# A change to a kernel

A Trainium2 kernel in raw Bass. Each change is traced through the code before it is run; then its result is given, and at the end why.

## The kernel

This version passes the check below. Parts that the changes do not touch are left out, as marked.

~~~python
from contextlib import ExitStack
import concourse.bass as bass
from concourse import mybir
F32 = mybir.dt.float32
I32 = mybir.dt.int32
# ... lines 6 to 11 stand in the diff
MASKED = -1e30
LOWEST = -3.4e38
BANK = 512
def wait(eng, sem, value):
    if not isinstance(value, int) or value > 0:
        eng.wait_ge(sem, value)
def xattn_moe(nc, x, ctx_rows, ctx_cols, mask, wq, wk_t, wv, bq, bk, bv, norm_scale, w_router_t,
              w_up_t, w_down_t, out):
    B, SQ, D = x.shape
    SK = ctx_rows.shape[1]
    E, _, H2 = w_up_t.shape
    H = H2 // 2
    QT = SQ // P
    UNITS = B * QT
    TOK = B * SQ
    KT = -(-SK // P)
    TAIL = SK - (KT - 1) * P
# ... lines 29 to 43 stand in the diff
        def sb(name, shape, dt=F32):
            return st.enter_context(nc.sbuf_tensor(name, shape, dt))
        def sem(name):
            return st.enter_context(nc.semaphore(name))
        wq_sb = sb("wq_sb", [P, D])
        wkt_sb = sb("wkt_sb", [P, D])
        wv_sb = sb("wv_sb", [P, D])
        wr_sb = sb("wr_sb", [P, E])
        wup_sb = sb("wup_sb", [P, E, H2])
        wdn_sb = sb("wdn_sb", [P, E, HC, D])
        bq_col = sb("bq_col", [P, 1])
        bk_col = sb("bk_col", [P, 1])
        bv_rows = sb("bv_rows", [P, D])
        norm_rows = sb("norm_rows", [P, D])
        ident = sb("ident", [P, P])
        spare = sb("spare", [P, 1])
        minus_half = sb("minus_half", [P, QT])
        iota_i = sb("iota_i", [P, E], I32)
        iota_f = sb("iota_f", [P, E])
        x_in = sb("x_in", [P, 2, QT, D])
        xn1 = sb("xn1", [P, 2, QT, D])
        ctx_sb = sb("ctx_sb", [P, 2, KT, D])
        ctxt_sb = sb("ctxt_sb", [P, 2, SK])
        mask_i = sb("mask_i", [B, SK], I32)
# ... lines 68 to 72 left out
        qbk = sb("qbk", [P, 2, QT])
        st1 = sb("st1", [P, QT, 6])
        mv1 = sb("mv1", [P, QT, 2])
        ve1 = sb("ve1", [P, QT])
        rstd1 = sb("rstd1", [P, QT])
# ... lines 78 to 86 left out
        x1 = sb("x1", [P, RING, D])
# ... lines 88 to 91 left out
        rstd2 = sb("rstd2", [P, 1])
        y = sb("y", [P, 2, D])
        ysq = sb("ysq", [P, D])
# ... lines 95 to 100 stand in the diff
        top_f = sb("top_f", [P, 2, 2])
# ... lines 102 to 118 stand in the diff
        ps_o = ps[:, 6, :]
        ps_misc = ps[:, 7, :]
        s_consts = sem("consts_loaded")
        s_experts = sem("experts_loaded")
        s_mbias = [sem(f"mbias_loaded{j}") for j in range(2)]
        s_x = [sem(f"x_loaded{j}") for j in range(2)]
        s_ctx = [sem(f"ctx_loaded{j}") for j in range(2)]
        s_ctxt = [sem(f"ctxt_loaded{j}") for j in range(2)]
# ... lines 127 to 138 stand in the diff
        s_attn = sem("attn_ready")
        s_xt = sem("xt_ready")
        s_qt = sem("qt_ready")
# ... lines 142 to 148 stand in the diff
        s_ot = sem("o_t_ready")
        s_xtc = sem("xt_copied")
# ... lines 151 to 156 stand in the diff
        s_max2 = sem("max2_done")
        s_ebias = sem("ebias_ready")
        s_gtc = sem("gt_copied")
# ... lines 160 to 162 left out
        s_x1 = sem("x1_ready")
# ... lines 164 to 176 left out
        s_xn2 = sem("xn2_ready")
        s_lg = sem("logits_copied")
# ... lines 179 to 181 left out
        s_topf = sem("top_f_ready")
        s_den = sem("den_ready")
        s_w1 = sem("gate1_ready")
        s_w2 = sem("gate2_ready")
        s_hot = sem("hot_ready")
# ... lines 187 to 206 stand in the diff
                b = 2 * i + j
                wait(sp, s_xn1, b - 1)
                wait(sp, s_xb, b - 1)
                sp.dma_start(x_in[:, j], x_tiles[b]).then_inc(s_x[j], 16)
                wait(sp, s_scores, QT * (b - 1))
                sp.dma_start(ctxt_sb[:, j], ctx_cols[b]).then_inc(s_ctxt[j], 16)
                if isinstance(i, int) and b == 0:
                    sp.wait_ge(s_mstore, 16)
                wait(sp, s_max, QT * (b - 1))
                sp.dma_start(mbias[:, j], mbias_dram[b].partition_broadcast(P)).then_inc(s_mbias[j], 16)
                wait(sp, s_pv, QT * (b - 1))
                sp.dma_start(ctx_sb[:, j, 0:KT - 1],
                             ctx_rows[b][0:(KT - 1) * P].rearrange("(t p) d -> p t d", p=P)).then_inc(s_ctx[j], 16)
                sp.dma_start(ctx_sb[0:TAIL, j, KT - 1], ctx_rows[b][(KT - 1) * P:SK]).then_inc(s_ctx[j], 16)
            sp.dma_start(mask_i[:], mask).then_inc(s_mask, 16)
            for dst, src in ((wq_sb[:], wq), (wkt_sb[:], wk_t), (bq_col[:], bq), (bk_col[:], bk)):
                sp.dma_start(dst, src).then_inc(s_consts, 16)
            load(0, 0)
            for dst, src in ((wv_sb[:], wv), (wr_sb[:], w_router_t), (bv_rows[:], bv.partition_broadcast(P)),
                             (norm_rows[:], norm_scale.partition_broadcast(P))):
                sp.dma_start(dst, src).then_inc(s_consts, 16)
# ... lines 228 to 246 stand in the diff
                wait(pool, s_base, QT * (b - 1))
                wait(pool, s_xn2, QT * (b - 1))
                for t in range(QT):
                    last = pool.tensor_tensor(x1[:, 2 * j + t], x_in[:, j, t], bv_rows[:], ALU.add)
                last.then_inc(s_xb, 1)
            def rstd_of_x(i, j):
                pool.wait_ge(s_ve1, 2 * i + j + 1)
                wait(pool, s_xn1, 2 * i + j)
                pool.tensor_tensor(rstd1[:], ve1[:], minus_half[:], ALU.pow).then_inc(s_rs1, 1)
            def slot(i, k):
                u = 4 * i + k
                if is_unit(u - 1):
                    pool.wait_ge(s_ve2, u)
                    wait(pool, s_y, u - 1)
                    pool.tensor_tensor(rstd2[:], ve2[:], minus_half[:, 0:1], ALU.pow).then_inc(s_rs2, 1)
                    pool.wait_ge(s_ms, u)
# ... lines 263 to 285 stand in the diff
            act.dma_start(mbias_dram, mbias_rows[:]).then_inc(s_mstore, 16)
            act.wait_ge(s_consts, N_CONSTS)
            def prep_xt(i, j):
                b = 2 * i + j
                act.wait_ge(s_xt, b + 1)
                wait(act, s_qt, b)
                act.activation(xt_sb[:], ps_misc[:, 0:SQ], ACT.Copy).then_inc(s_xtc, 1)
            def prep_qt(i, j):
                b = 2 * i + j
                act.wait_ge(s_qt, b + 1)
                wait(act, s_gt, b)
                act.activation(qt_sb[:], ps_misc[:, 0:SQ], ACT.Identity, bias=bq_col[:]).then_inc(s_qtc, 1)
            def exp_unit(i, k):
                u = 4 * i + k
                act.wait_ge(s_ebias, u + 1)
                wait(act, s_turned, GROUPS * (u - 1))
                wait(act, s_rsum, u - 3)
                act.activation(probs[:, k % 2], scores[:, k % 2], ACT.Exp, bias=ebias[:, k:k + 1], scale=SCALE,
                               accum_out=esum[:, k:k + 1]).then_inc(s_exp, 1)
            def slot(i, k):
                u = 4 * i + k
                nxt = (i, k // 2 + 1) if k < 2 else (i + 1, 0)
                prep = k % 2 == 0 and is_unit(u + 2)
                if prep:
                    prep_xt(*nxt)
                if is_unit(u):
                    wait(act, s_pv, u - 1)
                    for g in range(GROUPS - 1):
                        if g == 2 and prep:
                            prep_qt(*nxt)
                        act.wait_ge(s_turned, GROUPS * u + g + 1)
                        act.activation(probs_t[:, k % 2, g * BANK:(g + 1) * BANK], ps_turn[:, g % 2],
                                       ACT.Copy).then_inc(s_pt_act, 1)
                if is_unit(u + 1):
                    exp_unit(*((i, k + 1) if k < 3 else (i + 1, 0)))
                if is_unit(u):
                    act.wait_ge(s_pv, u + 1)
                    wait(act, s_attn, u - 1)
                    act.activation(o_t[:, k % 2], ps_o[:, 0:P], ACT.Copy).then_inc(s_ot, 1)
                if is_unit(u - 3):
                    act.wait_ge(s_sd, u - 2)
                    wait(act, s_gates, u - 4)
# ... lines 328 to 352 stand in the diff
                dve.memset(spare[:, 0:1], 0.0)
            def ln1(i, j):
                b = 2 * i + j
                dve.wait_ge(s_x[j], 16 * (i + 1))
                for t in range(QT):
                    last = dve.bn_stats(st1[:, t], x_in[:, j, t])
                last.then_inc(s_st1, 1)
                dve.wait_ge(s_st1, b + 1)
                take_waits()
                for t in range(QT):
                    last = dve.bn_aggr(mv1[:, t], st1[:, t])
                last.then_inc(s_mv1, 1)
                dve.wait_ge(s_mv1, b + 1)
                dve.tensor_scalar(ve1[:], mv1[:, :, 1], LN_EPS, None, ALU.add).then_inc(s_ve1, 1)
                dve.wait_ge(s_rs1, b + 1)
                wait(dve, s_xt, b - 1)
                for t in range(QT):
                    last = dve.tensor_scalar(xn1[:, j, t], x_in[:, j, t], mv1[:, t, 0:1], rstd1[:, t:t + 1],
                                             ALU.subtract, ALU.mult)
                last.then_inc(s_xn1, 1)
            def prep_gt(i, j):
                b = 2 * i + j
                dve.wait_ge(s_gt, b + 1)
                wait(dve, s_scores, QT * (b - 1))
                dve.tensor_copy(gt_sb[:, j], ps_misc[:, 0:SQ]).then_inc(s_gtc, 1)
                wait(dve, s_ebias, QT * (b - 1))
                dve.tensor_copy(qbk[:, j], ps_misc[:, SQ:SQ + QT]).then_inc(s_qbk, 1)
            def maximum(i, k):
# ... lines 381 to 385 left out
                wait(dve, s_exp, u - 1)
                take_waits()
                dve.tensor_tensor_reduce(out=scores[:, k % 2], in0=ps_scores[:, 0:SK], in1=mbias[:, j], scale=1.0,
                                         scalar=LOWEST, op0=ALU.add, op1=ALU.max,
# ... lines 390 to 392 left out
                dve.tensor_scalar(smax2[:, k:k + 1], smax[:, k:k + 1], c, -SCALE, ALU.add, ALU.mult).then_inc(s_max2, 1)
                dve.wait_ge(s_max2, u + 1)
                dve.scalar_tensor_tensor(ebias[:, k:k + 1], c, SCALE, smax2[:, k:k + 1], ALU.mult,
                                         ALU.add).then_inc(s_ebias, 1)
            def post(i, k, kk):
# ... lines 398 to 400 left out
                dve.reciprocal(rsum[:, r:r + 1], esum[:, r:r + 1]).then_inc(s_rsum, 1)
# ... lines 402 to 404 left out
                dve.scalar_tensor_tensor(x1[:, r], ps_o[:, 0:D], rsum[:, r:r + 1], x1[:, r], ALU.mult,
                                         ALU.add).then_inc(s_x1, 1)
            def ln2(i, kk):
                u = 4 * i + kk
                r, q = kk % 4, kk % 2
                dve.wait_ge(s_x1, u + 1)
# ... lines 411 to 415 left out
                dve.tensor_scalar(ve2[:], mv2[:, 1:2], LN_EPS, None, ALU.add).then_inc(s_ve2, 1)
                dve.wait_ge(s_rs2, u + 1)
                wait(dve, s_base, u - 1)
                dve.tensor_scalar(y[:, q], x1[:, r], mv2[:, 0:1], rstd2[:], ALU.subtract, ALU.mult).then_inc(s_y, 1)
                dve.wait_ge(s_y, u + 1)
                dve.tensor_tensor_reduce(out=ysq[:], in0=y[:, q], in1=y[:, q], scale=1.0, scalar=0.0, op0=ALU.mult,
                                         op1=ALU.add, accum_out=ss[:]).then_inc(s_ss, 1)
                dve.wait_ge(s_ss, u + 1)
# ... lines 424 to 429 stand in the diff
                q = kk % 2
                dve.wait_ge(s_logits, u + 1)
                dve.tensor_copy(logits[:], ps_misc[:, 0:E]).then_inc(s_lg, 1)
                dve.wait_ge(s_lg, u + 1)
# ... lines 434 to 438 left out
                wait(dve, s_e2, u)
                dve.tensor_tensor(sdiff[:], top[:, 1:2], top[:, 0:1], ALU.subtract).then_inc(s_sd, 1)
                dve.wait_ge(s_topi, u + 1)
                dve.tensor_copy(top_f[:, q], top_i[:, 0:2]).then_inc(s_topf, 1)
            def gates(i, kk):
                u = 4 * i + kk
# ... lines 445 to 462 stand in the diff
                if is_unit(u - 1):
                    post(i, k - 1, k - 1)
                if is_unit(u - 3):
                    route(i, k - 3)
                if is_unit(u + 1):
                    maximum(*((i, k + 1) if k < 3 else (i + 1, 0)))
                if k % 2 == 0 and is_unit(u + 2):
                    prep_gt(*nxt)
                if is_unit(u):
                    dve.wait_ge(s_turned, GROUPS * (u + 1))
                    wait(dve, s_pv, u - 1)
                    dve.tensor_copy(probs_t[0:TAIL, k % 2, (KT - 1) * P:KT * P],
                                    ps_turn[0:TAIL, (GROUPS - 1) % 2, 0:P]).then_inc(s_pt_dve, 1)
                if is_unit(u - 1):
                    ln2(i, k - 1)
                if is_unit(u - 4):
                    gates(i, k - 4)
                if k % 2 == 1 and is_unit(u + 3):
                    ln1(i + 1, k // 2)
            dve.wait_ge(s_mask, 16)
            dve.tensor_scalar(mbias_rows[:], mask_i[:], 0, MASKED, ALU.is_equal, ALU.mult).then_inc(s_mrows, 1)
            dve.wait_ge(s_iota, 1)
            ln1(0, 0)
            prep_gt(0, 0)
# ... lines 487 to 529 stand in the diff
            pe.wait_ge(s_ident, 1)
            def prep_xt(i, j, routed):
                b = 2 * i + j
                pe.wait_ge(s_xn1, b + 1)
                wait(pe, s_lg, routed)
                wait(pe, s_qbk, b)
                for t in range(QT):
                    last = pe.transpose(ps_misc[:, t * P:(t + 1) * P], xn1[:, j, t], ident[:])
                last.then_inc(s_xt, 1)
            def prep_qt(i, j):
                b = 2 * i + j
                pe.wait_ge(s_xtc, b + 1)
                pe.matmul(ps_misc[:, 0:SQ], wq_sb[:], xt_sb[:], start=True, stop=True).then_inc(s_qt, 1)
            def prep_gt(i, j):
                b = 2 * i + j
                pe.wait_ge(s_qtc, b + 1)
                pe.matmul(ps_misc[:, 0:SQ], wkt_sb[:], qt_sb[:], start=True, stop=True)
                for t in range(QT):
                    last = pe.matmul(ps_misc[:, SQ + t:SQ + t + 1], qt_sb[:, t * P:(t + 1) * P], bk_col[:],
                                     start=True, stop=True)
                last.then_inc(s_gt, 1)
            def score(i, k):
# ... lines 552 to 555 left out
                wait(pe, s_max, u)
                for c in range(0, SK, BANK):
                    n = min(BANK, SK - c)
                    last = pe.matmul(ps_scores[:, c:c + n], gt_sb[:, j, (k % 2) * P:(k % 2 + 1) * P],
                                     ctxt_sb[:, j, c:c + n], start=True, stop=True)
                last.then_inc(s_scores, 1)
            def turn(i, k, g):
# ... lines 563 to 565 left out
                if g < 2:
                    wait(pe, *((s_pt_act, 3 * u) if g == 0 else (s_pt_dve, u)))
                else:
                    pe.wait_ge(s_pt_act, 3 * u + g - 1)
                for t in range(4 * g, min(4 * g + 4, KT)):
                    n = batch_part(t)
                    last = pe.transpose(ps_turn[0:n, g % 2, (t - 4 * g) * P:(t - 4 * g + 1) * P],
                                        probs[:, k % 2, t * P:t * P + n], ident[:])
                last.then_inc(s_turned, 1)
            def times_ctx(i, k, g):
                u = 4 * i + k
                j = k // 2
                if g == 0:
                    pe.wait_ge(s_ctx[j], 32 * (i + 1))
                    wait(pe, s_x1, u)
# ... lines 581 to 584 left out
                for t in range(4 * g, min(4 * g + 4, KT)):
                    n = batch_part(t)
                    last = pe.matmul(ps_o[:, 0:P], ctx_sb[0:n, j, t], probs_t[0:n, k % 2, t * P:(t + 1) * P],
                                     start=t == 0, stop=t == KT - 1)
                if g == GROUPS - 1:
                    last.then_inc(s_pv, 1)
            def slot(i, k):
                u = 4 * i + k
                nxt = (i, k // 2 + 1) if k < 2 else (i + 1, 0)
                prep = k % 2 == 0 and is_unit(u + 2)
                if is_unit(u + 1):
                    score(*((i, k + 1) if k < 3 else (i + 1, 0)))
                if is_unit(u - 1):
                    pe.wait_ge(s_ot, u)
                    pe.matmul(ps_o[:, 0:D], o_t[:, (k - 1) % 2], wv_sb[:], start=True, stop=True).then_inc(s_attn, 1)
                if is_unit(u - 3):
                    pe.wait_ge(s_rtc, u - 2)
                    pe.matmul(ps_misc[:, 0:E], xnt[:, (k - 3) % 2], wr_sb[:], start=True, stop=True).then_inc(s_logits, 1)
                if prep:
                    prep_xt(*nxt, u - 2)
                if is_unit(u):
                    turn(i, k, 0)
                    turn(i, k, 1)
                    times_ctx(i, k, 0)
                if prep:
                    prep_qt(*nxt)
                if is_unit(u):
                    turn(i, k, 2)
                    times_ctx(i, k, 1)
                if prep:
                    prep_gt(*nxt)
                if is_unit(u):
                    turn(i, k, 3)
                    times_ctx(i, k, 2)
                    times_ctx(i, k, 3)
                if is_unit(u - 2):
                    pe.wait_ge(s_xn2, u - 1)
                    wait(pe, s_lg, u - 2)
                    if prep:
                        pe.wait_ge(s_qbk, 2 * nxt[0] + nxt[1] + 1)
                    pe.transpose(ps_misc[:, 0:P], xn2[:, (k - 2) % 2], ident[:]).then_inc(s_rt, 1)
            prep_xt(0, 0, 0)
# ... lines 627 to 676 stand in the diff
    import concourse.bacc as bacc
    from concourse.bass_utils import run_bass_kernel_spmd
# ... lines 679 to 697 left out
    aps = [nc.dram_tensor(n, a.shape, mybir.dt.from_np(a.dtype), kind="ExternalInput").ap() for n, a in arrays.items()]
    out = nc.dram_tensor("out", arrays["x"].shape, F32, kind="ExternalOutput").ap()
# ... lines 700 to 702 left out
~~~

## The check

Each version is built for the chip and then run in the instruction-level simulator with its race detector on. The run must end, and the outputs must be finite and agree with the reference within bounds. A version can fail by a data race, a semaphore race, a deadlock, NaN or inf, wrong values, a read of memory that it has not written, or a refusal by the build. The simulator fills memory that was never written with NaN and refuses most reads of bytes that still belong to an earlier tile. The race detector takes semaphore waits and drains, with what follows from them, as order. Queue order serves between TensorE's matmuls and transposes, except in the row-tile case below; on another engine it does not order a compute instruction's write after an earlier compute instruction's read, whatever the distance. It also counts as data races, when nothing orders them, two engines on one PSUM bank and 32-partition quadrant, reads included; two matmuls from different row tiles of one tiling mode into one bank and quadrant; and two Pool instructions in which different Q7 cores both read or both write the same 16 partitions, the cores being counted from each operand's start partition. A wait on an engine's compute instruction covers its earlier compute instructions. Most reads of SBUF or PSUM bytes last written under another tensor's name are refused, padding included.

## Change 1, to the kernel above

~~~diff
--- before.py
+++ after.py
@@ -6,6 +6,7 @@
 U32 = mybir.dt.uint32
 ALU = mybir.AluOpType
 ACT = mybir.ActivationFunctionType
+AX = mybir.AxisListType
 P = 128
 LN_EPS = 1e-5
 RMS_EPS = 1e-6
@@ -29,15 +30,25 @@
     GROUPS = -(-KT // 4)
     HC = H // P
     SCALE = float(D) ** -0.5
-    GT = 4
-    NG = UNITS // GT
     assert D == P and QT == 2 and B % 2 == 0 and B >= 6 and GROUPS == 4 and TAIL < P and HC == 2 and E == 8
     PAIRS = B // 2
     RING = 4
+    TOP_K = 2
+    GROUPS_D = 2
+    GU = UNITS // GROUPS_D
+    GB = TOP_K * GU + E
+    NB = GROUPS_D * GB
+    CH = 4
+    SB = 2 * CH
+    GC = GB // CH
+    SPLIT = GU // 4 + 1
+    assert GB % SB == 0 and GU % 4 == 0 and 1 < SPLIT < PAIRS - 1
     def batch_part(t):
         return P if t < KT - 1 else TAIL
     x_tiles = x.rearrange("b (t p) d -> b p t d", p=P)
     out_tiles = out.rearrange("b (t p) d -> p (b t) d", p=P)
+    rows_in = [nc.dram_tensor(f"rows_in{g}", [GB * P, D], F32, kind="Internal").ap() for g in range(GROUPS_D)]
+    rows_out = [nc.dram_tensor(f"rows_out{g}", [GB * P, D], F32, kind="Internal").ap() for g in range(GROUPS_D)]
     mbias_dram = nc.dram_tensor("mbias_dram", [B, SK], F32, kind="Internal").ap()
     st = ExitStack()
     with st:
@@ -95,6 +106,7 @@
         ss = sb("ss", [P, 1])
         rrms = sb("rrms", [P, 1])
         xn2 = sb("xn2", [P, 2, D])
+        xnt = sb("xnt", [P, 2, P])
         logits = sb("logits", [P, E])
         top = sb("top", [P, 8])
         top_i = sb("top_i", [P, 8], U32)
@@ -102,17 +114,40 @@
         sdiff = sb("sdiff", [P, 1])
         e2 = sb("e2", [P, 2, 1])
         den = sb("den", [P, 1])
-        gate = sb("gate", [P, 2])
-        hot1 = sb("hot1", [P, E])
-        hot2 = sb("hot2", [P, E])
-        xnt = sb("xnt", [P, 2, P])
-        xnt_all = sb("xnt_all", [P, TOK])
-        gates_all = sb("gates_all", [P, UNITS, E])
+        hot = sb("hot", [P, TOP_K, UNITS, E])
+        gate_all = sb("gate_all", [P, UNITS, TOP_K])
+        xn2_all = sb("xn2_all", [P, UNITS, D])
         base_all = sb("base_all", [P, UNITS, D])
-        th = sb("th", [P, 2, BANK])
-        sg = sb("sg", [P, 2, BANK])
-        h_t = sb("h_t", [P, 2, HC, BANK])
-        acc = sb("acc", [P, 2, GT, D])
+        place = sb("place", [P, TOP_K, UNITS], I32)
+        ones = sb("ones", [P, P])
+        before = sb("before", [P, P])
+        zeros = sb("zeros", [P, D])
+        keep = sb("keep", [P, E, GU])
+        count_i = sb("count_i", [P, GB], I32)
+        count_f = sb("count_f", [P, GB])
+        rows128 = sb("rows128", [P, GU])
+        chosen = sb("chosen", [P, GU, E])
+        rank = sb("rank", [P, GU, E])
+        total = sb("total", [P, E, GU])
+        upto = sb("upto", [P, E, GU])
+        filled = sb("filled", [P, E, GU])
+        blocks = sb("blocks", [P, E])
+        blocks_end = sb("blocks_end", [P, E])
+        first = sb("first", [P, E, GU])
+        spot = sb("spot", [P, GU, E])
+        spot_k = sb("spot_k", [P, TOP_K, GU, E])
+        place_f = sb("place_f", [P, TOP_K, GU])
+        past = sb("past", [P, GB, E])
+        owner_f = sb("owner_f", [P, GB])
+        owner = sb("owner", [P, NB], I32)
+        blk_x = sb("blk_x", [P, 2, CH, D])
+        blk_xt = sb("blk_xt", [P, 2, P])
+        th = sb("th", [P, 2, H])
+        sg = sb("sg", [P, 2, H])
+        hid = sb("hid", [P, 2, H])
+        hid_t = sb("hid_t", [P, 2, HC * P])
+        blk_y = sb("blk_y", [P, 2, CH, D])
+        got = sb("got", [P, GU, TOP_K, D])
         ps = st.enter_context(nc.psum_tensor("ps", [P, 8, BANK], F32))
         ps_scores = ps[:, 0:4, :].rearrange("p a b -> p (a b)")
         ps_turn = ps[:, 4:6, :]
@@ -127,12 +162,19 @@
         s_mask = sem("mask_loaded")
         s_mrows = sem("mask_bias_made")
         s_mstore = sem("mask_bias_stored")
-        s_stored = [sem(f"stored{j}") for j in range(2)]
+        s_stored = sem("stored")
+        s_cleared = sem("rows_cleared")
+        s_blk = [sem(f"block_rows_loaded{j}") for j in range(2)]
+        s_ybuf = [sem(f"result_buffer_stored{j}") for j in range(2)]
+        s_scat = [sem(f"rows_scattered{g}") for g in range(GROUPS_D)]
+        s_got = [sem(f"rows_gathered{n}") for n in range(GU)]
         s_pool = sem("pool_consts_set")
         s_ident = sem("ident_ready")
         s_xb = sem("x_plus_bv_ready")
         s_base = sem("base_ready")
-        s_xnt = sem("xnt_kept")
+        s_keep = sem("xn2_kept")
+        s_zeros = sem("zeros_set")
+        s_tables = sem("dispatch_tables_set")
         s_scores = sem("scores_ready")
         s_turned = sem("probs_turned")
         s_pv = sem("pv_done")
@@ -142,7 +184,10 @@
         s_gt = sem("gt_ready")
         s_rt = sem("rt_ready")
         s_logits = sem("logits_ready")
+        s_rank = sem("rank_ready")
+        s_bxt = sem("block_turned")
         s_up = sem("up_ready")
+        s_ht = sem("hidden_turned")
         s_down = sem("down_ready")
         s_exp = sem("exp_done")
         s_pt_act = sem("probs_t_by_act")
@@ -151,6 +196,8 @@
         s_qtc = sem("qt_copied")
         s_rtc = sem("rt_copied")
         s_e2 = sem("e2_ready")
+        s_bxc = sem("block_turned_copied")
+        s_htc = sem("hidden_turned_copied")
         s_th = sem("tanh_ready")
         s_iota = sem("iota_ready")
         s_max = sem("max_done")
@@ -187,20 +234,45 @@
         s_gates = sem("gates_ready")
         s_sg = sem("sg_ready")
         s_h = sem("h_ready")
-        s_acc = sem("acc_ready")
+        s_y2 = sem("block_result_ready")
+        s_plan = sem("dispatch_step")
+        s_rankc = sem("rank_copied")
+        s_place = sem("places_ready")
+        PLAN_STEPS = 12
+        s_owner = sem("owners_ready")
+        s_part = sem("first_choice_added")
+        s_final = sem("result_ready")
         block = st.enter_context(nc.Block())
         def is_unit(u):
             return not isinstance(u, int) or 0 <= u < UNITS
-        def slots(eng, slot):
-            for k in range(2 * QT):
+        def slots(eng, slot, between):
+            for k in range(4):
                 slot(0, k)
-            with eng.Fori(1, PAIRS - 1) as i:
-                for k in range(2 * QT):
+            with eng.Fori(1, SPLIT) as i:
+                for k in range(4):
                     slot(i, k)
-            for k in range(2 * QT):
+            between()
+            with eng.Fori(SPLIT, PAIRS - 1) as i:
+                for k in range(4):
+                    slot(i, k)
+            for k in range(4):
                 slot(PAIRS - 1, k)
             for k in range(4):
                 slot(PAIRS, k)
+        def is_block(m):
+            return not isinstance(m, int) or 0 <= m < NB
+        def steps(eng, step):
+            for k in range(SB):
+                step(0, k)
+            with eng.Fori(1, NB // SB - 1) as i:
+                for k in range(SB):
+                    step(i, k)
+            for k in range(SB):
+                step(NB // SB - 1, k)
+            for k in range(2):
+                step(NB // SB, k)
+        def shift(i, k, d, n):
+            return (i, k + d) if 0 <= k + d < n else (i + (1 if d > 0 else -1), k + d - (n if d > 0 else -n))
         @block.sync
         def _(sp):
             def load(i, j, first=False):
@@ -228,19 +300,41 @@
             load(0, 1)
             sp.dma_start(wup_sb[:], w_up_t.rearrange("e d h -> d e h")).then_inc(s_experts, 16)
             sp.dma_start(wdn_sb[:], w_down_t.rearrange("e (c p) d -> p e c d", p=P)).then_inc(s_experts, 16)
+            sp.wait_ge(s_zeros, 1)
+            for g in range(GROUPS_D):
+                sp.dma_start(rows_in[g].rearrange("(n p) d -> p n d", p=P),
+                             zeros[:].unsqueeze(1).broadcast_to([P, GB, D])).then_inc(s_cleared, 16)
             with sp.Fori(1, PAIRS) as i:
                 load(i, 0)
                 load(i, 1)
+            in_chunks = [t.rearrange("(c t p) d -> c p t d", t=CH, p=P) for t in rows_in]
+            out_chunks = [t.rearrange("(c t p) d -> c p t d", t=CH, p=P) for t in rows_out]
+            GI = GC // 2
+            def load_chunk(g, i2, j):
+                wait(sp, s_bxt, CH * (g * GC + 2 * i2 + j - 1))
+                sp.dma_start(blk_x[:, j], in_chunks[g][2 * i2 + j]).then_inc(s_blk[j], 16)
+            def store_chunk(g, i2, j):
+                sp.wait_ge(s_y2, CH * (g * GC + 2 * i2 + j + 1))
+                sp.dma_start(out_chunks[g][2 * i2 + j], blk_y[:, j]).then_inc(s_ybuf[j], 16)
+            for g in range(GROUPS_D):
+                sp.wait_ge(s_scat[g], 16 * TOP_K * GU)
+                for j in range(2):
+                    if g:
+                        store_chunk(g - 1, GI - 1, j)
+                    load_chunk(g, 0, j)
+                with sp.Fori(0, GI - 1) as i2:
+                    for j in range(2):
+                        store_chunk(g, i2, j)
+                        load_chunk(g, i2 + 1, j)
+            for j in range(2):
+                store_chunk(GROUPS_D - 1, GI - 1, j)
+            for u in range(0, UNITS, 4):
+                sp.wait_ge(s_final, u + 4)
+                sp.dma_start(out_tiles[:, u:u + 4], base_all[:, u:u + 4]).then_inc(s_stored, 16)
+            sp.wait_ge(s_stored, 16 * UNITS // 4)
         N_CONSTS = 8 * 16
         @block.gpsimd
         def _(pool):
-            pool.memset(ident[:], 0.0).then_inc(s_pool, 1)
-            pool.memset(minus_half[:], -0.5).then_inc(s_pool, 1)
-            pool.iota(iota_i[:], pattern=[[1, E]], base=0, channel_multiplier=0).then_inc(s_pool, 1)
-            pool.wait_ge(s_pool, 3)
-            pool.affine_select(out=ident[:], in_=ident[:], compare_op=ALU.not_equal, fill=1.0, base=0,
-                               pattern=[[-1, P]], channel_multiplier=1).then_inc(s_ident, 1)
-            pool.tensor_copy(iota_f[:], iota_i[:]).then_inc(s_iota, 1)
             def make_xb(i, j):
                 b = 2 * i + j
                 pool.wait_ge(s_x[j], 16 * (i + 1))
@@ -263,23 +357,71 @@
                     wait(pool, s_xn2, u - 1)
                     pool.tensor_tensor(rrms[:], ms[:], minus_half[:, 0:1], ALU.pow).then_inc(s_rr, 1)
                     pool.wait_ge(s_y, u)
-                    pool.tensor_tensor(base_all[:, bass.ds(u - 1, 1)] if not isinstance(u, int) else base_all[:, u - 1:u],
+                    pool.tensor_tensor(base_all[:, bass.ds(u - 1, 1)],
                                        x1[:, (k - 1) % 4:(k - 1) % 4 + 1], y[:, (k - 1) % 2:(k - 1) % 2 + 1],
                                        ALU.add).then_inc(s_base, 1)
-                if is_unit(u - 3):
-                    pool.wait_ge(s_rtc, u - 2)
-                    pool.tensor_copy(xnt_all[:, bass.ds((u - 3) * P, P)], xnt[:, (k - 3) % 2]).then_inc(s_xnt, 1)
+                    pool.wait_ge(s_xn2, u)
+                    pool.tensor_copy(xn2_all[:, bass.ds(u - 1, 1)], xn2[:, (k - 1) % 2:(k - 1) % 2 + 1]).then_inc(s_keep, 1)
                 if k == 3 and is_unit(u + 1):
                     make_xb(i + 1, 0)
                 if k == 1 and is_unit(u):
                     make_xb(i, 1)
                 if k % 2 == 1 and is_unit(u + 3):
                     rstd_of_x(i + 1, k // 2)
+            def scatter(g, n):
+                u, c = g * GU + n // TOP_K, n % TOP_K
+                if n == 0:
+                    pool.wait_ge(s_cleared, 16 * GROUPS_D)
+                    pool.wait_ge(s_place, g + 1)
+                    pool.wait_ge(s_keep, GU * (g + 1))
+                pool.indirect_dma_start(rows_in[g], bass.IndirectOffsetOnAxis(ap=place[:, c, u:u + 1], axis=0),
+                                        xn2_all[:, u], None).then_inc(s_scat[g], 16)
+            pool.memset(zeros[:], 0.0).then_inc(s_zeros, 1)
+            pool.memset(ident[:], 0.0).then_inc(s_pool, 1)
+            pool.memset(minus_half[:], -0.5).then_inc(s_pool, 1)
+            pool.iota(iota_i[:], pattern=[[1, E]], base=0, channel_multiplier=0).then_inc(s_pool, 1)
+            pool.wait_ge(s_pool, 3)
+            pool.affine_select(out=ident[:], in_=ident[:], compare_op=ALU.not_equal, fill=1.0, base=0,
+                               pattern=[[-1, P]], channel_multiplier=1).then_inc(s_ident, 1)
+            pool.tensor_copy(iota_f[:], iota_i[:]).then_inc(s_iota, 1)
             rstd_of_x(0, 0)
             rstd_of_x(0, 1)
+            pool.memset(ones[:], 1.0).then_inc(s_tables, 1)
+            pool.memset(keep[:], 1.0).then_inc(s_tables, 1)
+            pool.iota(count_i[:], pattern=[[1, GB]], base=0, channel_multiplier=0).then_inc(s_tables, 1)
+            pool.wait_ge(s_tables, 3)
+            pool.memset(keep[:, :, 0:1], 0.0).then_inc(s_tables, 1)
+            pool.affine_select(out=before[:], in_=ones[:], compare_op=ALU.is_gt, fill=0.0, base=0,
+                               pattern=[[1, P]], channel_multiplier=-1).then_inc(s_tables, 1)
+            pool.tensor_copy(count_f[:], count_i[:]).then_inc(s_tables, 1)
+            pool.wait_ge(s_tables, 6)
+            pool.tensor_scalar(rows128[:], count_f[:, 0:GU], float(P), None, ALU.mult).then_inc(s_tables, 1)
             pool.wait_ge(s_consts, N_CONSTS)
             make_xb(0, 0)
-            slots(pool, slot)
+            for k in range(4):
+                slot(0, k)
+            with pool.Fori(1, SPLIT) as i:
+                for k in range(4):
+                    slot(i, k)
+            sent = 0
+            for i in range(SPLIT, PAIRS + 1):
+                for k in range(4):
+                    slot(i, k)
+                    for _ in range(min(3, TOP_K * GU - sent) if 4 * i + k > 4 * SPLIT else 0):
+                        scatter(0, sent)
+                        sent += 1
+            for n in range(TOP_K * GU):
+                scatter(1, n)
+            for u in range(UNITS):
+                g, n = u // GU, u % GU
+                if n == 0:
+                    for j in range(2):
+                        pool.wait_ge(s_ybuf[j], 16 * (g + 1) * GC // 2)
+                if g:
+                    pool.wait_ge(s_final, u - GU + 1)
+                for c in range(TOP_K):
+                    pool.indirect_dma_start(got[:, n, c], None, rows_out[g],
+                                            bass.IndirectOffsetOnAxis(ap=place[:, c, u:u + 1], axis=0)).then_inc(s_got[n], 16)
         @block.scalar
         def _(act):
             act.wait_ge(s_mrows, 1)
@@ -328,25 +470,31 @@
                     act.activation(e2[:, (k - 3) % 2], sdiff[:], ACT.Exp).then_inc(s_e2, 1)
                 if is_unit(u - 2):
                     act.wait_ge(s_rt, u - 1)
-                    wait(act, s_xnt, u - 3)
                     wait(act, s_logits, u - 3)
                     act.activation(xnt[:, k % 2], ps_misc[:, 0:P], ACT.Copy).then_inc(s_rtc, 1)
             prep_xt(0, 0)
             prep_qt(0, 0)
             exp_unit(0, 0)
-            slots(act, slot)
-            def tanh(n, pr):
-                m = 2 * n + pr
-                act.wait_ge(s_up, m + 1)
-                wait(act, s_sg, m - 1)
-                act.activation(th[:, pr], ps[:, 2 * pr + 1], ACT.Tanh, scale=0.5).then_inc(s_th, 1)
-            def experts(i):
-                for e in range(E):
-                    for pr in range(HC):
-                        tanh(E * i + e, pr)
-            experts(0)
-            with act.Fori(1, NG) as i:
-                experts(i)
+            slots(act, slot, lambda: None)
+            def block_xt(i, k):
+                m = SB * i + k
+                act.wait_ge(s_bxt, m + 1)
+                wait(act, s_up, m - 1)
+                act.activation(blk_xt[:, k % 2], ps[:, k % 2, 0:P], ACT.Copy).then_inc(s_bxc, 1)
+            def step(i, k):
+                m = SB * i + k
+                if is_block(m + 1):
+                    block_xt(*shift(i, k, 1, SB))
+                if is_block(m):
+                    act.wait_ge(s_up, m + 1)
+                    wait(act, s_sg, m - 1)
+                    act.activation(th[:, k % 2], ps[:, 2 + k % 2, H:H2], ACT.Tanh, scale=0.5).then_inc(s_th, 1)
+                if is_block(m - 1):
+                    act.wait_ge(s_ht, m)
+                    wait(act, s_down, m - 2)
+                    act.activation(hid_t[:, (k - 1) % 2], ps[:, 4 + (k - 1) % 2, 0:HC * P], ACT.Copy).then_inc(s_htc, 1)
+            block_xt(0, 0)
+            steps(act, step)
         @block.vector
         def _(dve):
             def take_waits():
@@ -424,6 +572,7 @@
                 dve.tensor_scalar(ms[:], ss[:], 1.0 / D, RMS_EPS, ALU.mult, ALU.add).then_inc(s_ms, 1)
                 dve.wait_ge(s_rr, u + 1)
                 wait(dve, s_rt, u - 1)
+                wait(dve, s_keep, u - 1)
                 dve.scalar_tensor_tensor(xn2[:, q], y[:, q], rrms[:], norm_rows[:], ALU.mult, ALU.mult).then_inc(s_xn2, 1)
             def route(i, kk):
                 u = 4 * i + kk
@@ -445,18 +594,15 @@
                 q = kk % 2
                 dve.wait_ge(s_e2, u + 1)
                 dve.tensor_scalar(den[:], e2[:, q], 1.0, None, ALU.add).then_inc(s_den, 1)
+                dve.wait_ge(s_topf, u + 1)
+                for c in range(TOP_K):
+                    dve.tensor_scalar(hot[:, c, bass.ds(u, 1)].rearrange("p a e -> p (a e)"), iota_f[:],
+                                      top_f[:, q, c:c + 1], None, ALU.is_equal)
+                w = gate_all[:, bass.ds(u, 1)].rearrange("p a c -> p (a c)")
                 dve.wait_ge(s_den, u + 1)
-                dve.reciprocal(gate[:, 0:1], den[:]).then_inc(s_w1, 1)
+                dve.reciprocal(w[:, 0:1], den[:]).then_inc(s_w1, 1)
                 dve.wait_ge(s_w1, u + 1)
-                dve.tensor_tensor(gate[:, 1:2], gate[:, 0:1], e2[:, q], ALU.mult).then_inc(s_w2, 1)
-                dve.wait_ge(s_w2, u + 1)
-                dve.wait_ge(s_topf, u + 1)
-                dve.tensor_scalar(hot1[:], iota_f[:], top_f[:, q, 0:1], gate[:, 0:1], ALU.is_equal, ALU.mult)
-                dve.tensor_scalar(hot2[:], iota_f[:], top_f[:, q, 1:2], gate[:, 1:2], ALU.is_equal,
-                                  ALU.mult).then_inc(s_hot, 1)
-                dve.wait_ge(s_hot, u + 1)
-                dst = gates_all[:, bass.ds(u, 1)].rearrange("p a e -> p (a e)")
-                dve.tensor_tensor(dst, hot1[:], hot2[:], ALU.add).then_inc(s_gates, 1)
+                dve.tensor_tensor(w[:, 1:2], w[:, 0:1], e2[:, q], ALU.mult).then_inc(s_gates, 1)
             def slot(i, k):
                 u = 4 * i + k
                 nxt = (i, k // 2 + 1) if k < 2 else (i + 1, 0)
@@ -487,43 +633,69 @@
             maximum(0, 0)
             ln1(0, 1)
             dve.wait_ge(s_consts, N_CONSTS)
-            slots(dve, slot)
-            def hidden(n, e, pr):
-                m = 2 * n + pr
-                dve.wait_ge(s_th, m + 1)
-                dve.scalar_tensor_tensor(sg[:, pr], th[:, pr], 1.0, ps[:, 2 * pr + 1], ALU.add, ALU.mult).then_inc(s_sg, 1)
-                dve.wait_ge(s_sg, m + 1)
-                wait(dve, s_down, n - 1)
-                dve.scalar_tensor_tensor(h_t[:, e % 2, pr], sg[:, pr], 0.5, ps[:, 2 * pr], ALU.mult,
-                                         ALU.mult).then_inc(s_h, 1)
-            def combine(i, e, g2):
-                n = E * i + e
-                dve.wait_ge(s_down, n + 1)
-                if e > 0:
-                    dve.wait_ge(s_acc, GT * n)
-                for t in range(GT):
-                    tile = GT * i + t
-                    prev = acc[:, g2, t] if e else base_all[:, bass.ds(tile, 1)].rearrange("p a d -> p (a d)")
-                    w = gates_all[:, bass.ds(tile, 1)].rearrange("p a e -> p (a e)")[:, e:e + 1]
-                    dve.scalar_tensor_tensor(acc[:, g2, t], ps[:, 4 + e % 2, t * D:(t + 1) * D], w, prev, ALU.mult,
-                                             ALU.add).then_inc(s_acc, 1)
-            def experts(i, g2):
-                for e in range(E):
-                    for pr in range(HC):
-                        hidden(E * i + e, e, pr)
-                    if e:
-                        combine(i, e - 1, g2)
-                combine(i, E - 1, g2)
-            def pair(ii):
-                for g2 in range(2):
-                    wait(dve, s_stored[g2], 16 * ii)
-                    if g2 == 0:
-                        dve.wait_ge(s_base, UNITS)
-                        dve.wait_ge(s_gates, UNITS)
-                    experts(2 * ii + g2, g2)
-            pair(0)
-            with dve.Fori(1, NG // 2) as ii:
-                pair(ii)
+            def dispatch(g):
+                us = slice(g * GU, (g + 1) * GU)
+                done = [g * PLAN_STEPS]
+                def then(instruction):
+                    done[0] += 1
+                    instruction.then_inc(s_plan, 1)
+                    dve.wait_ge(s_plan, done[0])
+                if g == 0:
+                    dve.wait_ge(s_tables, 7)
+                dve.wait_ge(s_gates, (g + 1) * GU)
+                then(dve.tensor_tensor(chosen[:], hot[:, 0, us], hot[:, 1, us], ALU.add))
+                dve.wait_ge(s_rank, g + 1)
+                dve.tensor_copy(rank[:].rearrange("p u e -> p (u e)"), ps_misc[:, 0:GU * E])
+                then(dve.tensor_copy(total[:], ps_misc[:, GU * E:2 * GU * E].rearrange("p (u e) -> p e u", e=E)))
+                then(dve.tensor_tensor_scan(flat(upto), flat(keep), flat(total), 0.0, ALU.mult, ALU.add))
+                then(dve.tensor_tensor(filled[:], upto[:, :, GU - 1:GU].broadcast_to([P, E, GU]),
+                                       rows128[:].unsqueeze(1).broadcast_to([P, E, GU]), ALU.is_gt))
+                then(dve.tensor_reduce(blocks[:], filled[:], AX.X, ALU.add))
+                then(dve.tensor_tensor_scan(blocks_end[:], ones[:, 0:E], blocks[:], 0.0, ALU.mult, ALU.add))
+                dve.tensor_tensor(past[:], blocks_end[:].unsqueeze(1).broadcast_to([P, GB, E]),
+                                  count_f[:].unsqueeze(2).broadcast_to([P, GB, E]), ALU.is_le)
+                then(dve.tensor_tensor(blocks[:], blocks_end[:], blocks[:], ALU.subtract))
+                dve.tensor_reduce(owner_f[:], past[:], AX.X, ALU.add)
+                then(dve.tensor_tensor(first[:], upto[:], total[:], ALU.subtract))
+                then(dve.scalar_tensor_tensor(first[:], blocks[:].unsqueeze(2).broadcast_to([P, E, GU]), float(P), first[:],
+                                              ALU.mult, ALU.add))
+                dve.tensor_scalar(owner[:, g * GB:(g + 1) * GB], owner_f[:], E - 1.0, None, ALU.min).then_inc(s_owner, 1)
+                then(dve.tensor_tensor(spot[:], rank[:], first[:].rearrange("p e u -> p u e"), ALU.add))
+                for c in range(TOP_K):
+                    last = dve.tensor_tensor(spot_k[:, c], hot[:, c, us], spot[:], ALU.mult)
+                then(last)
+                then(dve.tensor_reduce(place_f[:], spot_k[:], AX.X, ALU.add))
+                dve.tensor_copy(place[:, :, us], place_f[:]).then_inc(s_place, 1)
+                assert done[0] == (g + 1) * PLAN_STEPS
+            def flat(t):
+                return t[:].rearrange("p a b -> p (a b)")
+            slots(dve, slot, lambda: dispatch(0))
+            dispatch(1)
+            def step(i, k):
+                m = SB * i + k
+                if is_block(m - 2):
+                    i2, k2 = shift(i, k, -2, SB)
+                    dve.wait_ge(s_down, m - 1)
+                    if k2 % CH == 0:
+                        wait(dve, s_ybuf[k2 // CH], 16 * i2)
+                    dve.tensor_copy(blk_y[:, k2 // CH, k2 % CH], ps[:, 6 + k % 2, 0:D]).then_inc(s_y2, 1)
+                if is_block(m):
+                    dve.wait_ge(s_th, m + 1)
+                    dve.scalar_tensor_tensor(sg[:, k % 2], th[:, k % 2], 1.0, ps[:, 2 + k % 2, H:H2], ALU.add,
+                                             ALU.mult).then_inc(s_sg, 1)
+                    dve.wait_ge(s_sg, m + 1)
+                    wait(dve, s_ht, m - 1)
+                    dve.scalar_tensor_tensor(hid[:, k % 2], sg[:, k % 2], 0.5, ps[:, 2 + k % 2, 0:H], ALU.mult,
+                                             ALU.mult).then_inc(s_h, 1)
+            steps(dve, step)
+            for u in range(UNITS):
+                g, n = u // GU, u % GU
+                dve.wait_ge(s_got[n], 16 * TOP_K * (g + 1))
+                dve.scalar_tensor_tensor(base_all[:, u], got[:, n, 0], gate_all[:, u, 0:1], base_all[:, u], ALU.mult,
+                                         ALU.add).then_inc(s_part, 1)
+                dve.wait_ge(s_part, u + 1)
+                dve.scalar_tensor_tensor(base_all[:, u], got[:, n, 1], gate_all[:, u, 1:2], base_all[:, u], ALU.mult,
+                                         ALU.add).then_inc(s_final, 1)
         @block.tensor
         def _(pe):
             pe.wait_ge(s_consts, N_CONSTS)
@@ -627,50 +799,58 @@
             prep_qt(0, 0)
             prep_gt(0, 0)
             score(0, 0)
-            slots(pe, slot)
-            def up(i, e):
-                n = E * i + e
-                for pr in range(HC):
-                    wait(pe, s_h, 2 * (n - 1) + pr + 1)
-                    for half in range(2):
-                        c = half * H + pr * P
-                        last = pe.matmul(ps[:, 2 * pr + half], wup_sb[:, e, c:c + P],
-                                         xnt_all[:, bass.ds(i * BANK, BANK)], start=True, stop=True)
-                    last.then_inc(s_up, 1)
-            def down(i, e):
-                n = E * i + e
-                pe.wait_ge(s_h, 2 * (n + 1))
-                wait(pe, s_acc, GT * (n - 1))
-                for t in range(GT):
+            def rank_rows(g):
+                pe.wait_ge(s_plan, g * PLAN_STEPS + 1)
+                pe.wait_ge(s_lg, min((g + 1) * GU + 1, UNITS))
+                pe.wait_ge(s_rtc, min((g + 1) * GU + 2, UNITS))
+                rows = chosen[:].rearrange("p u e -> p (u e)")
+                pe.matmul(ps_misc[:, 0:GU * E], before[:], rows, start=True, stop=True)
+                pe.matmul(ps_misc[:, GU * E:2 * GU * E], ones[:], rows, start=True, stop=True).then_inc(s_rank, 1)
+                pe.wait_ge(s_plan, g * PLAN_STEPS + 2)
+            slots(pe, slot, lambda: rank_rows(0))
+            rank_rows(1)
+            def turn_block(i, k):
+                m = SB * i + k
+                if k % CH == 0:
+                    pe.wait_ge(s_blk[k // CH], 16 * (i + 1))
+                wait(pe, s_bxc, m - 1)
+                pe.transpose(ps[:, k % 2, 0:P], blk_x[:, k // CH, k % CH], ident[:]).then_inc(s_bxt, 1)
+            def owner_of(m):
+                return pe.value_load(owner[0:1, bass.ds(m, 1)], min_val=0, max_val=E - 1)
+            def step(i, k):
+                m = SB * i + k
+                if is_block(m + 1):
+                    turn_block(*shift(i, k, 1, SB))
+                if is_block(m):
+                    e = owner_of(m)
+                    pe.wait_ge(s_bxc, m + 1)
+                    wait(pe, s_h, m - 1)
+                    pe.matmul(ps[:, 2 + k % 2], blk_xt[:, k % 2], wup_sb[:, bass.ds(e, 1)].rearrange("p a h -> p (a h)"),
+                              start=True, stop=True).then_inc(s_up, 1)
+                if is_block(m - 1):
+                    pe.wait_ge(s_h, m)
+                    wait(pe, s_htc, m - 2)
                     for c in range(HC):
-                        last = pe.matmul(ps[:, 4 + e % 2, t * D:(t + 1) * D], h_t[:, e % 2, c, t * P:(t + 1) * P],
-                                         wdn_sb[:, e, c], start=c == 0, stop=c == HC - 1)
-                last.then_inc(s_down, 1)
-            def experts(i):
-                for e in range(E):
-                    up(i, e)
-                    if e:
-                        down(i, e - 1)
-                down(i, E - 1)
+                        last = pe.transpose(ps[:, 4 + (k - 1) % 2, c * P:(c + 1) * P], hid[:, (k - 1) % 2, c * P:(c + 1) * P],
+                                            ident[:])
+                    last.then_inc(s_ht, 1)
+                if is_block(m - 2):
+                    e = owner_of(m - 2)
+                    pe.wait_ge(s_htc, m - 1)
+                    wait(pe, s_y2, m - 3)
+                    for c in range(HC):
+                        last = pe.matmul(ps[:, 6 + k % 2, 0:D], hid_t[:, k % 2, c * P:(c + 1) * P],
+                                         wdn_sb[:, bass.ds(e, 1), c].rearrange("p a d -> p (a d)"),
+                                         start=c == 0, stop=c == HC - 1)
+                    last.then_inc(s_down, 1)
             pe.wait_ge(s_experts, 32)
-            pe.wait_ge(s_xnt, UNITS)
             pe.wait_ge(s_max, UNITS)
             pe.wait_ge(s_pt_dve, UNITS)
             pe.wait_ge(s_pt_act, 3 * UNITS)
-            experts(0)
-            with pe.Fori(1, NG) as i:
-                experts(i)
-        @block.sync
-        def _(sp):
-            def store(ii):
-                for g2 in range(2):
-                    g = 2 * ii + g2
-                    sp.wait_ge(s_acc, GT * E * (g + 1))
-                    sp.dma_start(out_tiles[:, bass.ds(g * GT, GT)], acc[:, g2]).then_inc(s_stored[g2], 16)
-            with sp.Fori(0, NG // 2) as ii:
-                store(ii)
-            for g2 in range(2):
-                sp.wait_ge(s_stored[g2], 16 * (NG // 2))
+            pe.wait_ge(s_x1, UNITS)
+            pe.wait_ge(s_owner, GROUPS_D)
+            turn_block(0, 0)
+            steps(pe, step)
 def kernel(x, ctx_1024, mask_BxS2_ik0, L0_xattn_Wq, L0_xattn_bq, L0_xattn_Wk, L0_xattn_bk, L0_xattn_Wv,
            L0_xattn_bv, L0_ffn_norm_scale, L0_ffn_w_router, L0_ffn_w_up, L0_ffn_w_down):
     import numpy as np
~~~

### Trace

1. Hunks in diff order.
 - Header: `AX`, then GROUPS_D, GU, GB, NB, CH, SB, GC, SPLIT and their assert, plus DRAM tensors `rows_in`/`rows_out`.
 - Buffers: out go `xnt_all`, `gates_all`, `h_t`, `acc`. In come `hot`, `gate_all`, `xn2_all`, `place`, the plan tables, `blk_*`, `hid*`, `got`.
 - Semaphores: `s_blk`, `s_ybuf`, `s_scat`, `s_got`, `s_keep`, `s_plan` and others.
 - Loops: `slots` is split at SPLIT, and `steps` and `shift` are new.
 - SP: clearing, chunk loads and stores, final stores.
 - Pool: tables, `xn2_all` copy, scatter, gather.
 - ACT: the `s_xnt` wait is removed; block steps are added.
 - DVE: `s_keep` wait, new `gates`, `dispatch`, block steps, final sums.
 - PE: `rank_rows`, `turn_block`, dynamic expert weights.

2. Sizes. B is not printed. The asserts need B % 4 == 0 and SPLIT < PAIRS-1; B=8 fails (3<3) and B=16 gives GU=16, GB=40, NB=80, GC=10, SPLIT=5, PAIRS=8. B=16 is used below as a sample. The rank matmuls cover 2\*16\*8=256 columns, inside bank 7. Blocks per group: at most 4096/128 plus a remainder for 8 experts, below 40.

3. Space. At the sample, `xn2_all` and `got` add 16 KiB each, the block buffers about 17 KiB, the tables about 10 KiB; about 36 KiB leaves with `xnt_all`, `th`, `sg`, `h_t`, `acc`. Net growth is near 23 KiB. SK, B and several allocations are left out, so no total can be formed. This stays a risk.

4. Phase 1, removed and added waits. ACT overwrites `xnt[k%2]` for unit u-2; its last reader is the logits matmul of unit u-4, and `wait(act, s_logits, u - 3)` covers it. The Pool reader is gone. DVE overwrites `xn2[q]` of unit u; Pool's copy of u-2 is count u-1 of `s_keep`, exactly the new wait. Could Pool's `wait_ge(s_xn2, u)` form a cycle? DVE makes that value in `ln2(i, k-1)`, which from this Pool slot needs only rstd2 and rrms, both issued earlier in the Pool slot. No cycle.

5. New `gates`. `hot` reads `top_f[q]`, and `s_topf` is waited first. Later overwrites of `top_f[q]` follow the wait on `s_w1`, issued after the hot instructions and so covering them. `den` is overwritten next unit, after that same wait. `e2` is protected by `s_gates`, now on the last instruction. `s_hot` and `s_w2` no longer rise; no printed line waits on them, but lines 434-438 are left out.

6. Plan, first group. DVE reaches `dispatch(0)` after slot 19, where `gates(15)` has run: `s_gates` is 16. PE waits `s_lg`>=17 (`route(16)` in slot 19) and `s_rtc`>=18 (ACT slot 19, unit 17). Both come before the split. PE writes bank 7, DVE copies `rank` and `total`, and step 2 of `s_plan` releases PE. No engine touches bank 7 meanwhile. `then` is called 12 times: chosen, total, upto, filled, blocks, blocks_end, blocks minus, first, first, spot, spot_k, place_f. That equals PLAN_STEPS.

7. Plan hazards on DVE. `rank` and `past` carry no increment, yet a later `then` wait covers each before its reader. `owner_f` is reduced before step 8 and read after step 9. In group 1, `place_f` is overwritten after waits on later DVE instructions, which cover the old `tensor_copy`. `chosen` is overwritten after `s_rank` 1.

8. Plan arithmetic. `before[p, j]` is 1 where j>p, so lhsT.T @ rows counts earlier tokens in the tile. `keep` zeroes the scan at u=0 of each expert. `filled` counts 128\*j < n for j=0..15, that is ceil(n/128). `blocks_end - blocks` is the start, `upto - total` the earlier tiles. `past` counts ended experts, clipped to 7. Places are unique when the two chosen experts differ.

9. Tables. Pool waits 3 before using `ones` and `keep`, 6 before `rows128`; DVE waits 7; PE inherits that through `s_plan`. `zeros` precedes the clear DMA through `s_zeros`.

10. Scatter. Group 0 starts after Pool slot 21, needing `s_cleared` 32, `s_place` 1, `s_keep` 16. DVE's plan stands before its slot 20, so it does not need that Pool progress. Slots 21 to 31 send 30+2=32. SP waits 16\*32=512, the whole count, before reading. The Trainium skill warns that repeated destination indices lose data; step 8 makes them unique. Whether the detector treats separate indirect DMAs row by row cannot be settled from the code.

11. Chunks. Load of chunk c waits `s_bxt` 4(c-1): chunk c-2 is fully turned. Block 8 needs chunk 2, loaded after store 0; block 3's result comes at step 5, which turns block 6 of chunk 1, already loaded. At the group edge chunk 10 follows store 8 (result at step 37, turns block 38 of chunk 9). It needs `s_scat[1]`, which Pool issues before any gather. DVE's `s_ybuf` wait of 16\*i2 matches prior stores of that half.

12. Block pipeline, middle m=20. PE turns 21 into bank 1 after `s_bxc` 20; up to bank 2 after `s_h` 19 (block 18); turns 19 into bank 5 after `s_htc` 18 (block 17); down 18 to bank 6 after `s_y2` 17 (block 16). ACT's `blk_xt` waits `s_up`, its `hid_t` waits `s_down`. DVE reads the up bank only after `s_th`, so ACT and DVE never share it. First trip: the guards drop unmet blocks. Last: steps 80 and 81 finish block 79. No cycle: DVE waits for down(m-2), which needs nothing of h(m).

13. Phase change. Banks 0-3 are freed by `s_max`, 4-5 by `s_pt_dve` and `s_pt_act`, 6 by `s_x1`, 7 by the plan wait. `owner` is complete at `s_owner` 2 before `value_load`. Operands are legal: each DVE op has one PSUM input, Pool touches none, and PE writes fp32 within single banks.

14. Result. Gathers wait 80 then 160 on both `s_ybuf`. `s_got[n]` is waited at 32, and the second pair follows `s_final` of the first reader. Is Pool's `base_all` write ordered before DVE's read? Pool waits its own `s_keep` 32 before scatter(1), covering those writes, and the gather DMA carries that to DVE. `s_part` orders the two sums; stores reach 16\*8=128.

15. Forecast. The riskiest access is the indirect scatter into `rows_in`; `s_cleared`, unique places and `sp.wait_ge(s_scat[g], 16 * TOP_K * GU)` close it. Space and hidden lines remain doubts. No fault follows from the printed lines, so a pass is expected.

Verdict before the run: it passes the check (chance of passing: 75 in 100).

### Result

The version passed the check.

## Why change 1 passed

A near version failed with a data race:

~~~text
PsumBankConflict: PSUM bank conflict (core 0): PE WRITE(ps) and the earlier Activation READ(ps) both use PSUM bank 7, partitions 0-31, and nothing orders them: the earlier instruction is Activation instruction #159 and engine PE is only synchronized with Activation instructions through #155.
Prior Instruction I-1296 : ACT Activation wait:S[logits_ready]>=R[Activation_tmp_1142] out=[dt.float32@xnt_set+128:[[256, 128], [1, 128]]] in=[dt.float32@ps_set+3584:[[4096, 128], [1, 128]], 0, 1, 0] func=ActivationFunctionType.Copy  update:S[rt_copied]++1
[cut]
~~~

From that version to this one (the hunks that bear on the fault; 5 others are left out):

~~~diff
--- before.py
+++ after.py
@@ -804,9 +802,10 @@
             def rank_rows(g):
                 pe.wait_ge(s_plan, g * PLAN_STEPS + 1)
-                pe.wait_ge(s_lg, (g + 1) * GU)
-                pe.wait_ge(s_rtc, (g + 1) * GU)
+                pe.wait_ge(s_lg, min((g + 1) * GU + 1, UNITS))
+                pe.wait_ge(s_rtc, min((g + 1) * GU + 2, UNITS))
                 rows = chosen[:].rearrange("p u e -> p (u e)")
                 pe.matmul(ps_misc[:, 0:GU * E], before[:], rows, start=True, stop=True)
                 pe.matmul(ps_misc[:, GU * E:2 * GU * E], ones[:], rows, start=True, stop=True).then_inc(s_rank, 1)
+                pe.wait_ge(s_plan, g * PLAN_STEPS + 2)
             slots(pe, slot, lambda: rank_rows(0))
             rank_rows(1)
~~~

The weakest place is the first `rank_rows`, where PE writes bank 7 between two loops. The last loop slot before it is GU+3. There ACT copies unit GU+1, which raises `s_rtc` to GU+2, and DVE's `route` of unit GU raises `s_lg` to GU+1. The passing code waits for exactly these.

The near version waited only for GU on both. Its `s_plan` wait still led, through DVE's wait on the logits of unit GU, back to `s_rtc` GU+1. The copy of unit GU+1 stayed unordered. The message fits: the earlier access is an Activation read of bank 7 that updates `rt_copied`, waits on a register value as loop code does, and writes the second half of `xnt` (k=3). That it is unit GU+1 is likely, since the message gives no unit number.

The added `pe.wait_ge(s_plan, g * PLAN_STEPS + 2)` keeps PE's next bank 7 writes behind DVE's copies of `rank` and `total`. Its absence alone is not run. For group 1 `min(..., UNITS)` gives the near version's values.

The deciding rule is that two engines on one bank and quadrant need an order. The check and message apply it, and the Trainium skill's PSUM page calls such a collision a hardware error.

The trace in hindsight. Step 6 decided it: it recounted `s_lg`>=17 and `s_rtc`>=18 against slot 19, and named step 2 of `s_plan` as PE's release. Recounted with GU=16, all hold. Steps 2 and 3 used a sample B, because the shape is not printed. Step 5 noted that lines 434-438 are left out. The pass settles two open doubts for the simulator and build: the space total of step 3, and step 10's question whether the detector accepts separate indirect scatters into one tensor. It settles nothing about the chip there.

To carry over. When work on a shared PSUM bank is inserted between slots of a software pipeline, count each engine's last access to that bank in the preceding slot, including the stages running ahead of the group, and hold the next writer until the inserted results are copied out.
